# A change to a kernel

A Trainium2 kernel in Tile. Each change is traced through the code before it is run; then its result is given, and at the end why.

## The inputs

From the reference program:

~~~python
kernel_name = 'mk_adaln_attn_ffn_d1_seqx_r4_54a91e'
~~~

The reference program's inputs, by name, type and shape:

~~~text
x: float32 [32, 256, 256]
cond_1024: float32 [32, 256]
L0_cond_W1: float32 [256, 256]
L0_cond_b1: float32 [256]
L0_cond_W2: float32 [256, 256]
L0_cond_b2: float32 [256]
L0_attn_Wq: float32 [256, 256]
L0_attn_Wk: float32 [256, 256]
L0_attn_Wv: float32 [256, 256]
L0_attn_Wo: float32 [256, 256]
L0_cond2_base_layer: float32 [256, 256]
L0_cond2_w1: float32 [256, 256]
L0_cond2_b1: float32 [256]
L0_cond2_w2: float32 [256, 4096]
L0_cond2_b2: float32 [4096]
L0_cond2_ln_g: float32 [256]
L0_cond2_ln_b: float32 [256]
L0_ffn_ln1_weight: float32 [256]
L0_ffn_ln1_bias: float32 [256]
L0_ffn_ln2_weight: float32 [256]
L0_ffn_ln2_bias: float32 [256]
L0_ffn_qkv_weight: float32 [384, 256]
L0_ffn_proj_weight: float32 [256, 256]
L0_ffn_router_weight: float32 [256, 8]
L0_ffn_moe_w1: float32 [8, 256, 512]
L0_ffn_moe_w2: float32 [8, 512, 256]
~~~

## The kernel

This version passes the check below. Parts that the changes do not touch are left out, as marked.

~~~python
import math
from contextlib import ExitStack
import concourse.bass as bass
import concourse.tile as tile
from concourse import mybir
from concourse.masks import make_identity
from concourse._compat import with_exitstack
F32 = mybir.dt.float32
I32 = mybir.dt.int32
BF16 = mybir.dt.bfloat16
AF = mybir.ActivationFunctionType
ALU = mybir.AluOpType
AX = mybir.AxisListType
PSUM = bass.MemoryType.PSUM
DRAM = bass.MemoryType.DRAM
P = 128
S = 32
T = 256
D = 256
RANK = 8
NKV, QPK, HD = 4, 4, 16
NE, FF = 8, 512
NTOK = S * T
NJ = NTOK // P
NSG = NJ // 4
CAP = int(math.ceil(NTOK * 2 / NE * 1.25))
BLK = 256
SURE = CAP // T
PACK = NJ // 4
NR = 3 * 4 * SURE
EARLYB = 11
NB = 2 * NTOK // BLK + NE - 1 + EARLYB - 8
PLANS = (54, 62, NB)
AHEAD = 20
HALF = 2.3
EARLY = 3
IDBASE = 96 * 128
DR = D + NE
X1, X2, RS, NM, WX = 0, DR, 2 * DR, 2 * DR + 1, 2 * DR + 2
NEG = -3.0e38
EPS = 1e-5
@with_exitstack
def block_kernel(ctx: ExitStack, tc: tile.TileContext, a: dict, out: bass.AP):
    nc = tc.nc
    const = ctx.enter_context(tc.tile_pool(name="const", bufs=1))
    dram = ctx.enter_context(tc.tile_pool(name="dram", bufs=1, space=DRAM))
    xx_d = dram.tile([T, S, WX], F32, name="xx_d")
    z2_d = dram.tile([NTOK, D], F32, name="z2_d")
    res_d = dram.tile([NSG, P, 4 * D], F32, name="res_d")
    y_d = dram.tile([NB * BLK, D], F32, name="y_d")
    ident = const.tile([P, P], F32, name="ident")
    make_identity(nc, ident)
    neghalf = const.tile([P, 4], F32, name="neghalf")
    nc.vector.memset(neghalf, -0.5)
    ones_f = const.tile([P, P], F32, name="ones_f")
    nc.vector.memset(ones_f, 1.0)
    rwp = const.tile([P, 2, NE], F32, name="rwp")
    wp2 = const.tile([P, 2, DR], F32, name="wp2")
    rsum_wb = const.tile([P, 2, NE], F32, name="rsum_wb")
    def load(pool, name, shape, src, eng=None):
        t = pool.tile(shape, F32, name=name)
        (eng or nc.sync).dma_start(out=t, in_=src)
        return t
    def rstd_of(pool, mv, n, parts=P):
        ve = pool.tile([P, n], F32, name="ve")
        nc.gpsimd.tensor_scalar(ve[:parts], mv[:parts, :, 1], EPS, None, ALU.add)
        rs = pool.tile([P, n], F32, name="rs")
        nc.gpsimd.tensor_tensor(rs[:parts], ve[:parts], neghalf[:parts, :n], ALU.pow)
        return rs
    def stats(pool, mv, i, src, parts=P):
        st = pool.tile([P, nc.vector.BN_STATS_DIM], F32, name="st")
        nc.vector.bn_stats(st[:parts], src)
        nc.vector.bn_aggr(mv[:parts, i, :], st[:parts])
    xxp = ctx.enter_context(tc.tile_pool(name="xxp", bufs=EARLY))
    live2 = [{} for _ in range(NSG)]
    def fetch_steps(sg, lo, hi):
        src = xx_d[16 * sg : 16 * sg + 16].rearrange("(j b) s e -> b s j e", j=4)
        for b in range(4):
            nc.sync.dma_start(
                out=live2[sg]["xx"][32 * b + lo : 32 * b + hi], in_=src[b, lo:hi]
            )
    with ExitStack() as c1:
        k1 = c1.enter_context(tc.tile_pool(name="k1", bufs=1))
        w1 = c1.enter_context(tc.tile_pool(name="w1", bufs=2))
        pa = c1.enter_context(tc.tile_pool(name="pa", bufs=2, space=PSUM))
        live = [{} for _ in range(S)]
        def halves(name, src):
            return load(k1, name, [P, 2, src.shape[1]], src.rearrange("(c p) o -> p c o", p=P))
        def load_x(s):
            v = live[s]
            v["xt"] = w1.tile([P, 2, T], F32, name="xt", bufs=4)
            nc.sync.dma_start(out=v["xt"], in_=a["x_t"][s].rearrange("(c p) t -> p c t", p=P))
            v["xs"] = w1.tile([P, 2, D], F32, name="xs", bufs=6)
            nc.sync.dma_start(out=v["xs"], in_=a["x"][s].rearrange("(c p) d -> p c d", p=P))
        cond = load(k1, "cond", [S, D], a["cond"])
        w1t = halves("w1t", a["cond_w1t"])
        vec = load(k1, "vec", [P, 2, 5], a["vec"])
        w2t = halves("w2t", a["cond_w2t"])
        wq, wk = halves("wq", a["wq"]), halves("wk", a["wk"])
        load_x(0)
        wv, wot = halves("wv", a["wv"]), halves("wot", a["wot"])
        load_x(1)
        c2w1 = halves("c2w1", a["c2_w1"])
        c2b2 = load(k1, "c2b2", [P, 2, 2, RANK], a["c2_b2"])
        c2w2 = k1.tile([P, 2, 2, RANK * D], F32, name="c2w2")
        for f in range(2):
            nc.sync.dma_start(
                out=c2w2[:, :, f, :],
                in_=a["c2_w2"].rearrange("(c p) (f o) -> p c f o", p=P, f=2)[:, :, f, :],
            )
            if f == 0:
                load_x(2)
        rw = halves("rw", a["rw"])
        ln = load(const, "ln", [P, 2, 4], a["ln"])
        base_t = halves("base_t", a["base_t"])
        base = k1.tile([P, 2, DR], F32, name="base")
        nc.sync.dma_start(
            out=base[:, :, :D], in_=a["base"].rearrange("(c p) o -> p c o", p=P)
        )
        nc.sync.dma_start(out=wp2[:, :, :D], in_=a["wp2"])
        wp2t = load(k1, "wp2t", [P, 2, 2, P], a["wp2t"].rearrange("(c p) g k -> p c g k", p=P))
        cb1, cb2, c2b1, lng, lnb = (vec[:, :, i] for i in range(5))
        gate1 = k1.tile([P, 2, S], F32, name="gate1")
        ab = k1.tile([P, 2, 2, S, 2, 32], F32, name="ab")
        nc.gpsimd.memset(ab, 0.0)
        m_qk = k1.tile([P, 2, D], F32, name="m_qk")
        w_vo = k1.tile([P, 2, D], F32, name="w_vo")
        cmask = k1.tile([P, 3, P], F32, name="cmask")
        nc.gpsimd.memset(cmask, 0.0)
        for blk in (0, 2):
            nc.gpsimd.affine_select(
                out=cmask[:, blk, :], in_=cmask[:, blk, :], compare_op=ALU.is_ge,
                fill=NEG, base=0, pattern=[[-1, P]], channel_multiplier=1,
            )
        def dense(w, src):
            ps = pa.tile([P, 2, S], F32, name="ps_d", tag="b")
            for m in range(2):
                for c in range(2):
                    nc.tensor.matmul(
                        ps[:, m, :], lhsT=w[:, c, m * P : (m + 1) * P], rhs=src[:, c, :],
                        start=(c == 0), stop=(c == 1),
                    )
            return ps
        def turned(src):
            ps = pa.tile([P, 2, S], F32, name="ps_c", tag="d")
            for c in range(2):
                nc.tensor.transpose(ps[:, c, :], src[:, c * P : (c + 1) * P], ident[:S, :S])
            return ps
        def gates():
            cond_t = k1.tile([P, 2, S], F32, name="cond_t")
            nc.vector.tensor_copy(cond_t, turned(cond))
            ps = dense(w1t, cond_t)
            pre = k1.tile([P, 2, S], F32, name="pre")
            sg = k1.tile([P, 2, S], F32, name="sg")
# ... lines 155 to 159 left out
            hid = k1.tile([P, 2, S], F32, name="hid")
# ... lines 161 to 167 left out
        def folded(dst, lhs, rhs, scale):
            ps = pa.tile([P, 2, D], F32, name="ps_w", tag="c")
            for m in range(2):
                for c in range(2):
                    nc.tensor.matmul(
                        ps[:, m, :], lhsT=lhs[:, c, m * P : (m + 1) * P], rhs=rhs[:, c, :],
                        start=(c == 0), stop=(c == 1),
                    )
            nc.vector.tensor_scalar(dst, ps, scale, None, ALU.mult)
        def condition():
            mv = k1.tile([P, 1, 2], F32, name="mv")
            stats(k1, mv, 0, cond, S)
            rs = rstd_of(k1, mv, 1, S)
            zc = k1.tile([S, D], F32, name="zc")
# ... lines 182 to 185 left out
            ae_t = k1.tile([P, 2, S], F32, name="ae_t")
# ... lines 187 to 192 left out
            hg = k1.tile([P, 2, S], F32, name="hg")
            for c in range(2):
                nc.scalar.activation(hg[:, c, :], ps[:, c, :], AF.Gelu, bias=c2b1[:, c : c + 1])
            return hg
        def factors(hg, f, m):
            pf = pa.tile([P, RANK, S], F32, name="ps_f", tag="d")
# ... lines 199 to 210 left out
        brt = k1.tile([P, S // 2, NE], F32, name="brt")
        def routed():
            rwb = k1.tile([P, 2, 2, NE], F32, name="rwb")
# ... lines 214 to 219 left out
            p_b = pa.tile([P, 2, NE], F32, name="p_b", tag="d")
# ... lines 221 to 227 left out
            p_r = pa.tile([P, S // 2, NE], F32, name="p_r", tag="d")
# ... lines 229 to 235 left out
            nc.vector.tensor_copy(brt, p_r)
            return rwb
        def routed2(rwb):
            p_w = pa.tile([P, 2, NE], F32, name="p_w", tag="d")
# ... lines 240 to 246 left out
            p_c = pa.tile([P, 2, NE], F32, name="p_c", tag="d")
# ... lines 248 to 252 left out
        def turn_factors(s):
            p_ab = pa.tile([P, 2, 2, P], F32, name="p_ab", tag="d")
# ... lines 255 to 261 left out
            abt = w1.tile([P, 4 * P + NE], F32, name="abt")
# ... lines 263 to 265 left out
        def scale_y(s):
            v = live[s]
            yt = v["yt"] = w1.tile([P, 2, T], F32, name="yt")
            for c in range(2):
                nc.scalar.activation(
                    yt[:, c, :], v["xt"][:, c, :], AF.Copy, scale=gate1[:, c, s : s + 1]
                )
        def project(s):
            v = live[s]
            yt = v["yt"]
            p_z = pa.tile([P, 2, T], F32, name="p_z", tag="b")
# ... lines 277 to 282 left out
            zt = v["zt"] = w1.tile([P, 2, T], F32, name="zt")
            nc.vector.tensor_copy(zt, p_z)
            p_v = pa.tile([P, 2, D], F32, name="p_v", tag="c")
# ... lines 286 to 291 left out
            vs = v["vs"] = w1.tile([P, 2, D], F32, name="vs")
            nc.scalar.copy(vs, p_v)
        def layers(s):
            v = live[s]
            layer = v["layer"] = w1.tile([P, 2, DR], F32, name="layer")
            ps = [pa.tile([P, DR], F32, name=f"p_l{m}", tag="d") for m in range(2)]
            for m in range(2):
                q = slice(32 * (2 * (s % 2) + m), 32 * (2 * (s % 2) + m) + RANK)
                nc.tensor.matmul(
                    ps[m], lhsT=v["abt"][q, m * P : (m + 1) * P], rhs=v["abt"][q, 2 * P :],
                    start=True, stop=True,
                )
            for m in range(2):
                nc.vector.tensor_tensor(layer[:, m, :], ps[m], base[:, m, :], ALU.add)
        rows = []
        for i in range(3):
            t = k1.tile([P, 2, WX], F32, name=f"o12_{i}")
            nc.gpsimd.memset(t[:, :, D:DR], 0.0)
            rows.append(t)
        def softmax(s):
            v = live[s]
            yt, zt = v["yt"], v["zt"]
            p_s = pa.tile([P, 3, P], F32, name="p_s", tag="b")
# ... lines 315 to 324 left out
            sc = v["sc"] = w1.tile([P, 3, P], F32, name="sc")
            nc.vector.tensor_tensor(sc, p_s, cmask, ALU.add)
            nmax = w1.tile([P, 2], F32, name="nmax")
            nc.vector.tensor_reduce(nmax[:, 0:1], sc[:, 0, :], AX.X, ALU.max, negate=True)
            nc.vector.tensor_reduce(nmax[:, 1:2], sc[:, 1:3, :], AX.XY, ALU.max, negate=True)
            ssum = w1.tile([P, 2], F32, name="ssum")
# ... lines 331 to 335 left out
            rsum = v["rsum"] = w1.tile([P, 2], F32, name="rsum")
            nc.vector.reciprocal(rsum, ssum)
        def transpose_p(s):
            v = live[s]
            p_t = pa.tile([P, 3, P], F32, name="p_t", tag="a")
            for blk in range(3):
                nc.tensor.transpose(p_t[:, blk, :], v["sc"][:, blk, :], ident)
            pt = v["pt"] = w1.tile([P, 3, P], F32, name="pt")
            nc.scalar.copy(pt, p_t)
        def attend(s):
            v = live[s]
            pt, vs = v["pt"], v["vs"]
            p_o = pa.tile([P, 2, D], F32, name="p_o", tag="c")
            nc.tensor.matmul(p_o[:, 0, :], lhsT=pt[:, 0, :], rhs=vs[:, 0, :], start=True, stop=True)
            for t in range(2):
# ... lines 351 to 353 left out
                )
            o12 = v["o12"] = rows[s % 3]
            for t in range(2):
                nc.vector.scalar_tensor_tensor(
# ... lines 358 to 360 left out
        def transpose_x1(s):
            v = live[s]
            p_y = pa.tile([P, 2, T], F32, name="p_y", tag="a")
            for c in range(2):
                for t in range(2):
                    nc.tensor.transpose(
                        p_y[:, c, t * P : (t + 1) * P], v["o12"][:, t, c * P : (c + 1) * P],
                        ident,
                    )
            x1t = v["x1t"] = w1.tile([P, 2, T], F32, name="x1t")
            nc.scalar.copy(x1t, p_y)
        def low_rank(s):
            v = live[s]
            o12 = v["o12"]
            mv = w1.tile([P, 2, 2], F32, name="mv1")
            for t in range(2):
                p_2 = pa.tile([P, DR], F32, name="p_2", tag="c")
                for c in range(2):
                    nc.tensor.matmul(
                        p_2, lhsT=v["x1t"][:, c, t * P : (t + 1) * P],
                        rhs=v["layer"][:, c, :], start=(c == 0), stop=(c == 1),
                    )
                nc.vector.tensor_tensor(o12[:, t, X2:RS], p_2, o12[:, t, :DR], ALU.add)
                stats(w1, mv, t, o12[:, t, X2 : X2 + D])
            rs = rstd_of(w1, mv, 2)
            nc.gpsimd.tensor_copy(o12[:, :, RS], rs)
            nm = w1.tile([P, 2], F32, name="nm")
            nc.gpsimd.tensor_tensor(nm, mv[:, :, 0], rs, ALU.mult)
            nc.gpsimd.tensor_scalar(o12[:, :, NM], nm, -1.0, None, ALU.mult)
            nc.gpsimd.dma_start(
                out=xx_d[:, s, :].rearrange("(t p) e -> p t e", p=P), in_=o12
            )
# ... lines 393 to 398 left out
        for s in range(S + 1):
# ... lines 400 to 411 left out
            if s == 5:
                bothp = const.tile([P, 1 + NE * NJ], BF16, name="both")
                both = bothp[:, 1:].rearrange("p (e j) -> p e j", e=NE)
                nc.vector.memset(bothp[:, 0:1], 0.0)
                fresh = const.tile([P, NE, NJ], BF16, name="fresh")
                nc.vector.memset(fresh, 1.0)
                nc.vector.memset(fresh[:, :, 0], 0.0)
                scale_g = const.tile([P, NSG], F32, name="scale_g")
# ... lines 420 to 424 left out
                rev = const.tile([P, NE], F32, name="rev")
# ... lines 426 to 429 left out
                def bf(name, src):
                    t = const.tile(src.shape, BF16, name=name)
                    nc.vector.tensor_copy(t, src)
                    return t
                with tc.tile_pool(name="cst", bufs=1) as cst:
                    same = cst.tile([P, 4, S], F32, name="same")
                    lowb = cst.tile([P, 4, S], F32, name="lowb")
# ... lines 437 to 446 left out
                    lows = cst.tile([P, 4, S], F32, name="lows")
# ... lines 448 to 454 left out
                    ones = cst.tile([P, P], F32, name="ones")
                    nc.vector.memset(ones, 1.0)
                    lowp = cst.tile([P, P], F32, name="lowp")
                    nc.gpsimd.affine_select(
                        out=lowp, in_=ones, compare_op=ALU.is_gt, fill=0.0, base=0,
                        pattern=[[1, P]], channel_multiplier=-1,
                    )
                    icolf = cst.tile([P, P], F32, name="icolf")
                    nc.gpsimd.iota(
                        icolf, pattern=[[1, P]], base=0, channel_multiplier=0,
                        allow_small_or_imprecise_dtypes=True,
                    )
                    same = bf("same_b", same).rearrange("p b s -> p (b s)")
                    lowb = bf("lowb_b", lowb).rearrange("p b s -> p (b s)")
                    lows = bf("lows_b", lows).rearrange("p b s -> p (b s)")
                    ones = bf("ones_b", ones)
                    lowp = bf("lowp_b", lowp)
                    irowf = cst.tile([P, 2 * NB], F32, name="irowf")
                    nc.gpsimd.iota(
                        irowf, pattern=[[1, 2 * NB]], base=0, channel_multiplier=0,
                        allow_small_or_imprecise_dtypes=True,
                    )
                    icol = bf("icol_b", icolf.unsqueeze(2).to_broadcast([P, P, 8]))
                    irow = bf("irow_b", irowf)
                freshg = const.tile([P, NE, NSG + 1], BF16, name="freshg")
                nc.vector.memset(freshg, 1.0)
                nc.vector.memset(freshg[:, :, 0], 0.0)
                freshg = freshg.rearrange("p e g -> p (e g)")
                freshc = const.tile([P, NE, PACK], BF16, name="freshc")
                nc.vector.memset(freshc, 1.0)
                nc.vector.memset(freshc[:, :, 0], 0.0)
                rowbits = const.tile([P, NJ], I32, name="rowbits")
                nc.gpsimd.iota(rowbits, pattern=[[P, NJ]], base=IDBASE, channel_multiplier=1)
                nc.vector.tensor_scalar(rowbits, rowbits, 16, None, ALU.logical_shift_left)
                rb2 = const.tile([P, NJ, 2], BF16, name="rb2")
                nc.vector.tensor_copy(
                    rb2, rowbits.bitcast(F32).unsqueeze(2).to_broadcast([P, NJ, 2])
                )
                rb2c = const.tile([P, PACK, 2], BF16, name="rb2c")
                for q in range(3):
                    for b in range(4):
                        r = SURE * (4 * q + b)
                        nc.sync.dma_start(
                            out=rb2c[r : r + SURE],
                            in_=rb2[32 * b : 32 * b + SURE, PACK * q : PACK * (q + 1)],
                        )
                prow = const.tile([P, 1], F32, name="prow")
                nc.gpsimd.iota(
                    prow, pattern=[[0, 1]], base=0, channel_multiplier=1,
                    allow_small_or_imprecise_dtypes=True,
                )
                prow_s = const.tile([P, 1], F32, name="prow_s")
                nc.vector.tensor_scalar(prow_s, prow, float(BLK), None, ALU.mult)
                wqkv = load(const, "wqkv", [P, 2, 384], a["wqkv"].rearrange("(c p) m -> p c m", p=P))
                kmask = const.tile([P, 2, 2], F32, name="kmask")
                nc.vector.tensor_reduce(
                    kmask.rearrange("p g b -> p b g"),
                    ident.rearrange("p (h b g d) -> p b g h d", h=2, b=2, g=2), AX.XY, ALU.add,
                )
                nc.vector.tensor_scalar(kmask, kmask, 1.0 / math.sqrt(HD), None, ALU.mult)
                tmask = const.tile([P, 2, S], F32, name="tmask")
                nc.gpsimd.memset(tmask, 0.0)
                vbd = []
                for i in range(5):
                    vb = const.tile([P, NKV, 4, HD + 1], F32, name=f"vbd{i}")
                    nc.vector.memset(vb, 0.0)
                    vbd.append(vb)
                for b in range(4):
                    q = slice(32 * b, 32 * b + 32)
                    for vb in vbd:
                        nc.vector.memset(vb[q, :, b, HD:], 1.0)
                    nc.gpsimd.affine_select(
                        out=tmask[q], in_=tmask[q], compare_op=ALU.is_ge, fill=NEG, base=0,
                        pattern=[[0, 2], [-1, S]], channel_multiplier=1,
                    )
            if s == 29:
                for sg in range(EARLY):
                    live2[sg]["xx"] = xxp.tile([P, 4, WX], F32, name="xx")
                    fetch_steps(sg, 0, 28)
            if s > 0:
                transpose_x1(s - 1)
            if 0 < s < S - 1:
                scale_y(s + 1)
            if s > 0:
                low_rank(s - 1)
            if s < S:
                transpose_p(s)
            if s + 1 < S:
                project(s + 1)
            if s < S and s % 2 == 0:
                turn_factors(s)
            if s < S:
                layers(s)
                attend(s)
    keep = ctx.enter_context(tc.tile_pool(name="keep", bufs=1))
    ln1w, ln1b, ln2w, ln2b = (ln[:, :, i] for i in range(4))
    wall = keep.tile([P, NE, 2, FF * 2], F32, name="wall")
    hot1 = keep.tile([P, NE, NJ], BF16, name="hot1")
    prob = keep.tile([P, NJ, 2], F32, name="prob")
    gap = keep.tile([P, NJ], F32, name="gap")
    yrow = keep.tile([P, NJ, 2], I32, name="yrow")
    src_row = keep.tile([P, NB, 2], I32, name="src_row")
    eids = [keep.tile([1, P], I32, name=f"eid{i}") for i in range(2)]
    plan = keep.tile([P, 1], I32, name="plan")
    logits = keep.tile([P, NJ, NE], F32, name="logits")
    hot1c = keep.tile([P, NE, PACK], BF16, name="hot1c")
    bothc = keep.tile([P, 2 + NE * PACK], BF16, name="bothc")
    slots1 = keep.tile([P, NJ, 2], F32, name="slots1")
    in1 = keep.tile([P, NE, 3 * PACK], BF16, name="in1")
    other = keep.tile([P, NE, 3 * PACK], BF16, name="other")
    nc.gpsimd.memset(slots1, 0.0)
    nc.gpsimd.memset(in1, 0.0)
    nc.gpsimd.memset(bothc[:, :2], 0.0)
    ep = ctx.enter_context(tc.tile_pool(name="ep", bufs=1))
    xts = [ep.tile([P, 2, BLK], F32, name=f"xt{i}") for i in range(2)]
    hts = [ep.tile([P, 4, BLK], F32, name=f"ht{i}") for i in range(2)]
    yss = [ep.tile([P, 2, D], F32, name=f"ys{i}") for i in range(2)]
    warm = ep.tile([P, 1], F32, name="warm")
    o2 = ctx.enter_context(tc.tile_pool(name="o2", bufs=2))
    ereg = nc.vector.alloc_register("ereg")
    xgs, wcs = [], []
    def gather(n):
        for h in range(2):
            nc.gpsimd.indirect_dma_start(
                out=xgs[n % 4][:, h, :], out_offset=None,
                in_=z2_d[: 3 * PACK * P, :] if n < EARLYB else z2_d[:, :],
                in_offset=bass.IndirectOffsetOnAxis(ap=src_row[:, n, h : h + 1], axis=0),
            )
    def weights(n):
        eid, at_ = (eids[0], n) if n < EARLYB else (eids[1], n - EARLYB)
        nc.vector.load(ereg, eid[0:1, at_ : at_ + 1], bass_reorder=False)
        e = nc.vector.snap(ereg, min_val=0, max_val=NE - 1)
        nc.vector.tensor_copy(
            wcs[n % 2].rearrange("p a f -> p (a f)"),
            wall[:, bass.ds(e, 1), :, :].rearrange("p e a f -> p (e a f)"),
        )
    def turn_in(n, ps):
        for c in range(2):
            for h in range(2):
                nc.tensor.transpose(
                    ps[:, c, h, :], xgs[n % 4][:, h, c * P : (c + 1) * P], ident
                )
        for c in range(2):
            nc.vector.tensor_scalar(
                xts[n % 2][:, c, :], ps[:, c].rearrange("p h s -> p (h s)"),
                ln2w[:, c : c + 1], ln2b[:, c : c + 1], ALU.mult, ALU.add,
            )
    def hidden(n, f2, ps):
        we1 = wcs[n % 2][:, 0].rearrange("p (c f) -> p c f", c=2)
        for i in range(2):
            f = 2 * f2 + i
            for c in range(2):
                nc.tensor.matmul(
                    ps[:, i, :], lhsT=we1[:, c, f * P : (f + 1) * P],
                    rhs=xts[n % 2][:, c, :], start=(c == 0), stop=(c == 1),
                )
        nc.scalar.activation(
            hts[n % 2][:, 2 * f2 : 2 * f2 + 2, :], ps, AF.Gelu_apprx_tanh
        )
    def result(n, ps):
        we2 = wcs[n % 2][:, 1].rearrange("p (c d) -> p c d", c=4)
        for h in range(2):
            for f in range(4):
                nc.tensor.matmul(
                    ps[:, h, :], lhsT=hts[n % 2][:, f, h * P : (h + 1) * P],
                    rhs=we2[:, f, :], start=(f == 0), stop=(f == 3),
                )
        nc.scalar.copy(yss[n % 2], ps)
        nc.sync.dma_start(
            out=y_d[BLK * n : BLK * (n + 1), :].rearrange("(p h) d -> p h d", h=2),
            in_=yss[n % 2],
        )
    todo = []
    def advance(us):
        while todo and us > 0:
            cost = next(todo[0], "end")
            if cost == "end":
                todo.pop(0)
            elif cost is None:
                break
            else:
                us -= cost
    order = ctx.enter_context(ExitStack())
    order.enter_context(tc.manual_schedule())
    with ExitStack() as c2:
        w2 = c2.enter_context(tc.tile_pool(name="w2", bufs=2))
        pb = c2.enter_context(tc.tile_pool(name="pb", bufs=2, space=PSUM))
        tiles = [{} for _ in range(NJ)]
        def transposed(src, dst, c, w, b):
            ps = pb.tile([P, 4 * P], F32, name="ps_n", tag="a")
            for j in range(4):
                nc.tensor.transpose(
                    ps[:, j * P : (j + 1) * P], src[:, j, c * P : (c + 1) * P], ident
                )
            nc.scalar.activation(
                dst[:, c, :], ps, AF.Identity, bias=b[:, c : c + 1], scale=w[:, c : c + 1]
            )
        def fetch(sg):
            if sg < EARLY:
                return fetch_steps(sg, 28, S)
            v = live2[sg]
            v["xx"] = (w2 if sg % 4 == EARLY else xxp).tile(
                [P, 4, WX], F32, name="xx", bufs=1 if sg % 4 == EARLY else EARLY
            )
            nc.sync.dma_start(
                out=v["xx"],
                in_=xx_d[16 * sg : 16 * sg + 16].rearrange("(j b) s e -> (b s) j e", j=4),
            )
        def normalise(sg, j):
            v = live2[sg]
            if j == 0:
                v["z"] = w2.tile([P, 4, D], F32, name="z")
            nc.scalar.activation(
                v["z"][:, j, :], v["xx"][:, j, X2 : X2 + D], AF.Identity,
                bias=v["xx"][:, j, NM : NM + 1], scale=v["xx"][:, j, RS : RS + 1],
            )
        def turn(sg, c):
            v = live2[sg]
            if c == 0:
                v["lnt"] = w2.tile([P, 2, 4 * P], F32, name="lnt")
            transposed(v["z"], v["lnt"], c, ln1w, ln1b)
        def project(n):
            v, j = tiles[n], n % 4
            ps = pb.tile([P, 384], F32, name="p_qkv", tag="q")
            for c in range(2):
                nc.tensor.matmul(
                    ps, lhsT=live2[n // 4]["lnt"][:, c, j * P : (j + 1) * P],
                    rhs=wqkv[:, c, :], start=(c == 0), stop=(c == 1),
                )
            qk = v["qk"] = w2.tile([P, 10, S], F32, name="qk", bufs=3)
            nc.vector.transpose(qk.rearrange("p n s -> p (n s)"), ps[:, :320])
            vb = vbd[n % 5]
            for b in range(4):
                q = slice(32 * b, 32 * b + 32)
                nc.scalar.copy(
                    vb[q, :, b, :HD], ps[q, 320:].rearrange("p (g d) -> p g d", g=NKV)
                )
            kb = v["kb"] = w2.tile([P, 2, 4, S], F32, name="kb", bufs=3)
            nc.gpsimd.tensor_tensor(
                kb, qk[:, 8:, :].unsqueeze(2).to_broadcast([P, 2, 4, S]),
                kmask.rearrange("p g b -> p (g b)").unsqueeze(1).unsqueeze(3)
                .to_broadcast([P, 2, 4, S]),
                ALU.mult,
            )
        def scores(n):
            v = tiles[n]
            p_s = v["p_s"] = pb.tile([P, 2, 4 * P], F32, name="p_sc", tag="s", bufs=1)
            for gp in range(2):
                for h in range(2):
                    q = slice(64 * h, 64 * h + 64)
                    nc.tensor.matmul(
                        p_s[:, h, P * gp : P * (gp + 1)],
                        lhsT=v["qk"][q, 4 * gp : 4 * gp + 4, :].rearrange("p h s -> p (h s)"),
                        rhs=v["kb"][q, gp].rearrange("p n t -> p (n t)"), start=True, stop=True,
                    )
        def mask(n):
            v = tiles[n]
            p_s = v["p_s"]
            sc = v["sc"] = w2.tile([P, 16, S], F32, name="sc2", bufs=3)
            hgt = [P, 2, 4, 2 * S]
            nc.vector.tensor_tensor(
                sc.rearrange("p (g h b) t -> p h g (b t)", g=4, h=2),
                p_s[:, :, : 2 * P].rearrange("p h (g t) -> p h g t", g=4),
                tmask.rearrange("p b t -> p (b t)").unsqueeze(1).unsqueeze(1).to_broadcast(hgt),
                ALU.add,
            )
            mx = w2.tile([P, 16], F32, name="mx", bufs=3)
            nc.vector.tensor_reduce(mx, sc, AX.X, ALU.max)
            nc.gpsimd.tensor_tensor(
                sc, sc, mx.unsqueeze(2).to_broadcast([P, 16, S]), ALU.subtract
            )
        def turn_scores(n):
            v = tiles[n]
            ps = pb.tile([P, NKV, P], F32, name="ps_t", tag="a")
            for g in range(NKV):
                nc.tensor.transpose(
                    ps[:, g, :], v["sc"][:, 4 * g : 4 * g + 4, :].rearrange("p b t -> p (b t)"),
                    ident,
                )
            v["pt"] = w2.tile([P, NKV, P], F32, name="pt2")
            nc.scalar.activation(v["pt"], ps, AF.Exp)
        def values(n):
            v = tiles[n]
            p_a = pb.tile([P, 2, 4, 2, HD + 1], F32, name="p_av", tag="v", bufs=1)
# ... lines 739 to 744 left out
            rsm = w2.tile([P, 16], F32, name="rsm")
            nc.vector.reciprocal(rsm, pa16[:, :, HD])
            av = w2.tile([P, 16, HD], F32, name="av")
# ... lines 748 to 750 left out
            ao = v["ao"] = w2.tile([P, 2, P], F32, name="ao")
# ... lines 752 to 754 left out
        def output(n):
            v, j = live2[n // 4], n % 4
            xx = v["xx"]
            if j == 0:
                v["h1"] = o2.tile([P, 4, DR], F32, name="h1", bufs=3)
                v["mv2"] = o2.tile([P, 4, 2], F32, name="mv2")
                v["res"] = o2.tile([P, 4, D], F32, name="res", bufs=3)
                for w, o in ((a["moe_w1"], 0), (a["moe_w2"], 1)):
                    if n % 8 == 0:
                        c = 2 if o == 0 else 4
                        nc.sync.dma_start(
                            out=wall[:, n // 8, o, :].rearrange("p (c f) -> p c f", c=c),
                            in_=w[n // 8].rearrange("(c p) f -> p c f", p=P),
                        )
            h1 = v["h1"][:, j, :]
            p_p = pb.tile([P, DR], F32, name="p_pr", tag="p", bufs=1)
            for gp in range(2):
# ... lines 772 to 774 left out
                )
            nc.vector.tensor_tensor(h1, p_p, xx[:, j, X2:RS], ALU.add)
            nc.gpsimd.tensor_tensor(v["res"][:, j, :], h1[:, :D], xx[:, j, :D], ALU.add)
            stats(w2, v["mv2"], j, h1[:, :D])
        def normalise2(sg):
            v = live2[sg]
            rs2 = rstd_of(o2, v["mv2"], 4)
            nm2 = o2.tile([P, 4], F32, name="nm2")
            nc.gpsimd.tensor_tensor(nm2, v["mv2"][:, :, 0], rs2, ALU.mult)
            nc.gpsimd.tensor_scalar(nm2, nm2, -1.0, None, ALU.mult)
            v["rs2"], v["nm2"] = rs2, nm2
        def rows2(sg, j):
            v = live2[sg]
            nc.scalar.activation(
                v["h1"][:, j, :D], v["h1"][:, j, :D], AF.Identity, bias=v["nm2"][:, j : j + 1],
                scale=v["rs2"][:, j : j + 1],
            )
        def judge(sg):
            v = live2[sg]
            rs2, nm2 = v["rs2"], v["nm2"]
            je = [P, 4, NE]
            lg = logits[:, 4 * sg : 4 * sg + 4, :]
            of_mean = o2.tile(je, F32, name="of_mean")
# ... lines 798 to 808 left out
        def store(sg):
            v = live2[sg]
            nc.sync.dma_start(
                out=z2_d[4 * P * sg : 4 * P * (sg + 1), :].rearrange("(j p) d -> p j d", p=P),
                in_=v["h1"][:, :, :D],
            )
            nc.sync.dma_start(
                out=res_d[sg], in_=v["res"].rearrange("p j d -> p (j d)")
            )
        def route(first, n):
# ... lines 819 to 821 left out
            def tmp(name, shape):
                return o2.tile([P, 16] + shape, F32, name=name)[:, :n]
            def over_e(t):
                return t.unsqueeze(2).to_broadcast(je)
            revb = rev.unsqueeze(1).to_broadcast(je)
            hots = [
                hot1[:, :, js].rearrange("p e j -> p j e"),
                o2.tile([P, 16, NE], BF16, name="r_hot")[:, :n],
            ]
            left, val = lg, []
            cost = 0.22 if n > 8 else 0.19
            for k in range(2):
                vk = tmp(f"r_v{k}", [])
# ... lines 835 to 859 left out
        def at(i, first, f, *args):
            sg = (i - first) // 4
            if (i - first) % 4 == 0 and 0 <= sg < NSG:
                f(sg, *args)
        def by_expert(t):
            return t[:, : NE * PACK].rearrange("p (e j) -> p e j", e=NE)
        def packed(q):
            yield from route(PACK * q, PACK)
            for b in range(4):
                r = SURE * (4 * q + b)
                for t, u in ((both, by_expert(bothc[:, 2:])), (hot1, hot1c)):
                    nc.sync.dma_start(
                        out=u[r : r + SURE],
                        in_=t[32 * b : 32 * b + SURE, :, PACK * q : PACK * (q + 1)],
                    )
        def early():
            yield None
            mem = w2.tile([P, 4, D], F32, name="z").rearrange("p a b -> p (a b)")
            used = [0]
            def cut(n, dtype=F32):
                words = n if dtype is not BF16 else (n + 1) // 2
                t = mem[:, used[0] : used[0] + words]
                used[0] += words
                return (t if dtype is F32 else t.bitcast(dtype))[:, :n]
            ej = [NR, NE, PACK]
            def over_j(t):
                return t[:NR].unsqueeze(2).to_broadcast(ej)
            prec = cut(NE * PACK, BF16)
            chosen = bothc[:, 2:]
# ... lines 889 to 895 left out
            ps = pb.tile([P, 4 * P], F32, name="ps_c", tag="a")
# ... lines 897 to 949 left out
            none, col = cut(n2), cut(2 * n2, BF16)
            where, pi, ci, hi = (cut(n2, I32) for _ in range(4))
            part = cut(n2, BF16)
            nc.vector.tensor_scalar(
# ... lines 954 to 958 left out
            )
            split(pi[:NR], ci[:NR], hi[:NR], part[:NR], col[:NR], where[:NR])
            yield 0.9
            for q in range(3):
                for b in range(4):
                    r, rows = SURE * (4 * q + b), slice(32 * b, 32 * b + SURE)
                    js = slice(PACK * q, PACK * (q + 1))
                    nc.sync.dma_start(
                        out=slots1[rows, js, :].rearrange("p j k -> p (j k)"),
                        in_=slots[r : r + SURE],
                    )
                    nc.sync.dma_start(
                        out=in1[rows, :, js], in_=by_expert(inc)[r : r + SURE]
                    )
            late, cnt, cnti = cut(NE), cut(1), cut(1, I32)
# ... lines 974 to 994 left out
            ps = pb.tile([P, 4 * P], F32, name="p_c2", tag="q")
# ... lines 996 to 1003 left out
        def columns(out, col, n):
            k = col.shape[1] // 2
            dims = [col.shape[0], k, n // 2, 2]
            nc.vector.tensor_tensor(
                out.rearrange("p (k n h) -> p k n h", k=k, h=2),
                irow[: dims[0], :n].rearrange("p (n h) -> p n h", h=2).unsqueeze(1)
                .to_broadcast(dims),
                col.rearrange("p (k h) -> p k h", h=2).unsqueeze(2).to_broadcast(dims),
                ALU.is_equal,
            )
        def numbered(rows, bits):
            k = bits.shape[1]
            rows = rows.rearrange("p (k n h) -> p k n h", k=k, h=2)
            nc.vector.tensor_tensor(
                rows, rows, bits.unsqueeze(2).to_broadcast(rows.shape), ALU.mult
            )
        def split(pi, ci, hi, part, col, where):
            nc.vector.tensor_scalar(
                pi, where, 1, P - 1, ALU.logical_shift_right, ALU.bitwise_and
# ... lines 1023 to 1026 left out
            )
            nc.vector.tensor_scalar(hi, where, 1, 0, ALU.bitwise_and, ALU.bitwise_or)
            dims = [*ci.shape, 2]
            nc.vector.tensor_tensor(
                col.rearrange("p (k h) -> p k h", h=2), ci.unsqueeze(2).to_broadcast(dims),
                hi.unsqueeze(2).to_broadcast(dims), ALU.add,
            )
        def rows_of(table, tab, rows):
            nc.vector.tensor_scalar(tab, table.bitcast(I32), 16, None, ALU.logical_shift_right)
            nc.vector.tensor_scalar(
                rows.rearrange("p n h -> p (n h)"), tab, IDBASE, 0, ALU.subtract, ALU.max
            )
        def experts_of(late, cnt, cnti, diag, i=0, ps=None):
# ... lines 1040 to 1046 left out
            if ps is None:
                ps = pb.tile([P, 4 * P], F32, name="p_eid", tag="a")
# ... lines 1049 to 1051 left out
        for i in range(-13, NJ + 1):
# ... lines 1053 to 1062 left out
            if 0 <= i < NJ:
                values(i)
            advance(0.2 if i < 3 * PACK + 2 else 1.4)
            if i == NJ:
                hidden(0, 0, pb.tile([P, 2, BLK], F32, name="ps_h", tag="a"))
            if 0 <= i - 1 < NJ:
                output(i - 1)
            if i == NJ:
                hidden(0, 1, pb.tile([P, 2, BLK], F32, name="ps_h", tag="a"))
            if 0 <= i + 2 < NJ:
                scores(i + 2)
            if i == NJ - 1:
                turn_in(0, pb.tile([P, 2, 2, P], F32, name="ps_x0", tag="q"))
# ... lines 1076 to 1091 left out
            if i == NJ - 3:
                while not begun:
                    advance(99)
                room = [xxp.tile([P, 4, WX], F32, name="xx") for _ in range(3)]
# ... lines 1096 to 1106 left out
    pc = ctx.enter_context(tc.tile_pool(name="pc", bufs=1, space=PSUM))
    p_x = pc.tile([P, 2, 2, P], F32, name="ps_xt")
    p_hs = [pc.tile([P, 2, BLK], F32, name=f"ps_h{i}") for i in range(2)]
    p_ys = [pc.tile([P, 2, D], F32, name=f"ps_y{i}") for i in range(2)]
    with tc.tile_pool(name="rt", bufs=1) as rt, tc.tile_pool(
        name="rw", bufs=4
    ) as rwk, tc.tile_pool(name="rt_ps", bufs=1, space=PSUM) as rps:
        ej = [P, NE, NJ]
        flat = "p g e -> p (g e)"
        def t1(name, n=NSG, dtype=F32):
            return rt.tile([P, n, NE], dtype, name=name)
        def by_tile(t):
            return t.rearrange("p g e -> p e g").unsqueeze(3).to_broadcast([P, NE, NSG, 4])
        def over_j(t):
            return t.unsqueeze(3).to_broadcast([P, NE, NSG, 4])
        def earlier(name, src):
            t = rt.tile(ej, BF16, name=name)
            nc.vector.tensor_tensor_scan(
                t.rearrange("p e j -> p (e j)"), src[:, :-1],
                fresh.rearrange("p e j -> p (e j)"), 0.0, ALU.add, ALU.mult,
            )
            return t
        def rest():
            pre = earlier("pre", bothp)
            yield 1.2
            tot = rt.tile([P, NE], BF16, name="tot")
            nc.vector.tensor_tensor(tot, pre[:, :, NJ - 1], both[:, :, NJ - 1], ALU.add)
            keptp = rt.tile([P, 1 + NE * NJ], BF16, name="kept")
# ... lines 1135 to 1137 left out
            p_row = rps.tile(ej, F32, name="p_row", tag="long")
# ... lines 1139 to 1144 left out
            for js, t in ((slice(0, 3 * PACK), other), (slice(3 * PACK, NJ), both)):
                nc.vector.scalar_tensor_tensor(
                    kept[:, :, js], p_row[:, :, js], float(CAP),
                    t if t is other else t[:, :, js], ALU.is_lt, ALU.mult,
                )
            yield 0.75
# ... lines 1151 to 1153 left out
            p_run = rps.tile([P, NSG + 1, NE], F32, name="p_run", tag="small")
# ... lines 1155 to 1164 left out
            p_rank = rps.tile(ej, F32, name="p_rank")
# ... lines 1166 to 1192 left out
            cand = rt.tile([P, 1 + NE * (NSG + 1)], F32, name="cand")
# ... lines 1194 to 1199 left out
            last = rt.tile([P, NE, NSG + 1], F32, name="last")
# ... lines 1201 to 1204 left out
            jump = rt.tile([P, NE, NSG], F32, name="jump")
# ... lines 1206 to 1208 left out
            slot = rt.tile(ej, F32, name="slot")
# ... lines 1210 to 1230 left out
            slots = rt.tile([P, n2], F32, name="slots")
            slotk = slots.rearrange("p (j k) -> p j k", k=2)
            sums = rt.tile([P, NJ], F32, name="sums")
# ... lines 1234 to 1237 left out
            of_k = rt.tile(ej, F32, name="of_k")
# ... lines 1239 to 1245 left out
            none = rt.tile([P, n2], F32, name="none")
# ... lines 1247 to 1249 left out
            where = rt.tile([P, n2], I32, name="where")
            nc.vector.scalar_tensor_tensor(where, slots, -1.0, none, ALU.add, ALU.add)
            part = rt.tile([P, n2], BF16, name="part")
            col = rt.tile([P, 2 * n2], BF16, name="col")
            ints = [rt.tile([P, n2], I32, name=f"int{i}") for i in range(3)]
            split(*ints, part, col, where)
            yield 1.7
            late = rt.tile([P, NSG * NE], F32, name="late")
# ... lines 1258 to 1260 left out
            yield from experts_of(
                late, rt.tile([P, 1], F32, name="cnt"), rt.tile([P, 1], I32, name="cnti"),
                rt.tile([P, P], BF16, name="diag"), 1,
                rps.tile([P, P], F32, name="p_eid", tag="small"),
            )
            nbc = 2 * (NB - EARLYB)
            p_tab = rps.tile([P, nbc], F32, name="p_tab", tag="long")
            ready = []
            for g in range(n2 // 8 + 1):
# ... lines 1270 to 1276 left out
                if g < n2 // 8:
                    oh = rwk.tile([P, P, 8], BF16, name="oh")
# ... lines 1279 to 1283 left out
                    wid = rwk.tile([P, 8, nbc], BF16, name="wid")
# ... lines 1285 to 1287 left out
                    for j in range(4):
                        w = wid[:, 2 * j : 2 * j + 2].rearrange("p i n -> p (i n)")
                        if j == 3 and g % 2:
                            numbered(w, rb2[:, 4 * g + j : 4 * g + j + 1])
                        else:
                            nc.scalar.activation(
                                w, w, AF.Copy,
# ... lines 1295 to 1297 left out
                    ready.append((oh, wid, g))
                    if g % 2 or g == n2 // 8 - 1:
                        yield None
            rows_of(p_tab, rt.tile([P, nbc], I32, name="tab"), src_row[:, EARLYB:, :])
            begun.append(True)
            yield 0.6
            over = rt.tile([P, NSG], F32, name="over")
# ... lines 1305 to 1308 left out
            most = rt.tile([P, 1], F32, name="most")
            nc.vector.tensor_reduce(most, over, AX.X, ALU.max)
            small = rt.tile([P, len(PLANS) - 1], F32, name="small")
# ... lines 1312 to 1317 left out
            half = rt.tile([P, NJ], F32, name="half")
# ... lines 1319 to 1324 left out
            moved = rt.tile([P, n2], F32, name="moved")
# ... lines 1326 to 1337 left out
        for n in range(AHEAD):
            if n:
                for f2 in range(2):
                    hidden(n, f2, p_hs[f2])
            else:
                at(65, 5, normalise2)
                at(66, 6, judge)
# ... lines 1345 to 1372 left out
    def experts(count, ready, w3):
        groups = [{} for _ in range(NSG)]
        def fetch_rows(j):
            g, i = j // 4, j % 4
            v = groups[g]
            if i == 0:
                v["rs"] = w3.tile([P, 4, D], F32, name="rs")
                nc.sync.dma_start(
                    out=v["rs"].rearrange("p j d -> p (j d)"), in_=res_d[g]
                )
            upto = ready[g] * BLK
            for k in range(2):
                yg = v[i, k] = w3.tile([P, D], F32, name=f"yg{k}", bufs=8)
# ... lines 1386 to 1389 left out
        def combine(j):
            g, i = j // 4, j % 4
            v = groups[g]
            if i == 0:
                v["ot"] = w3.tile([P, 4, D], F32, name="ot")
            for k in range(2):
                nc.vector.scalar_tensor_tensor(
                    v["ot"][:, i, :], v[i, k], prob[:, j, k : k + 1],
                    v["rs"][:, i, :] if k == 0 else v["ot"][:, i, :], ALU.mult, ALU.add,
                )
            if i == 3:
                for b in range(4):
                    nc.sync.dma_start(
                        out=out_v[b, :, 4 * g : 4 * g + 4, :],
                        in_=v["ot"][32 * b : 32 * b + 32],
                    )
        fetched, due = 0, []
        for n in range(AHEAD, count):
# ... lines 1408 to 1417 left out
            for _ in range(2):
                if fetched < NJ and ready[fetched // 4] <= n:
                    fetch_rows(fetched)
                    due.append((n + 2, fetched))
                    fetched += 1
        while due or fetched < NJ:
            while fetched < NJ and len(due) < 8:
                fetch_rows(fetched)
# ... lines 1426 to 1428 left out
    def arm(count, ready):
        with tc.tile_pool(name="w3", bufs=2) as w3, tc.manual_schedule():
            experts(count, ready, w3)
    which = nc.values_load(plan[0:1, 0:1], min_val=0, max_val=len(PLANS) - 1)
    with ExitStack() as elses:
        for i, count in enumerate(PLANS):
            if i == len(PLANS) - 1:
                arm(count, [min(EARLYB + 4 * g + 11, NB) for g in range(NSG)])
            else:
                with tc.If(which == i) as cmp:
                    arm(count, [AHEAD + (count - AHEAD) * (g + 1) // NSG for g in range(NSG)])
                elses.enter_context(cmp.Else())
def _layout(i):
    import numpy as np
    def col(v):
        return v.reshape(2, P).T
    w2 = i["L0_cond2_w2"].reshape(D, 2, D, RANK).transpose(0, 1, 3, 2).reshape(D, 2 * RANK * D)
    b2 = i["L0_cond2_b2"].reshape(2, 2, P, RANK).transpose(2, 0, 1, 3)
# ... lines 1447 to 1449 left out
    wp = i["L0_ffn_proj_weight"].reshape(D, 2, 2, QPK, HD).transpose(3, 2, 4, 1, 0)
    return {
        "x": i["x"], "x_t": i["x"].transpose(0, 2, 1), "cond": i["cond_1024"],
        "cond_w1t": i["L0_cond_W1"].T, "cond_w2t": i["L0_cond_W2"].T,
# ... lines 1454 to 1467 left out
def kernel(**inputs):
# ... lines 1469 to 1473 left out
    for name, v in _layout({k: np.asarray(v) for k, v in inputs.items()}).items():
        v = np.ascontiguousarray(v)
        arrays[f"in_{name}_dram"] = v
        args[name] = nc.dram_tensor(
            f"in_{name}_dram", v.shape, mybir.dt.from_np(v.dtype), kind="ExternalInput"
        ).ap()
    out = nc.dram_tensor("out_0_dram", (S, T, D), F32, kind="ExternalOutput").ap()
    with tile.TileContext(nc) as tc:
        block_kernel(tc, args, out)
    r = run_bass_kernel_spmd(nc, [arrays], core_ids=[0])
    return r.results[0]["out_0_dram"]
~~~

## The check

Each version is built for the chip and then run in the instruction-level simulator with its race detector on. The run must end, and the outputs must be finite and agree with the reference within bounds. A version can fail by a data race, a semaphore race, a deadlock, NaN or inf, wrong values, a read of memory that it has not written, or a refusal by the build. The simulator fills memory that was never written with NaN and refuses most reads of bytes that still belong to an earlier tile. Tile gives a tile its slot at its first write; tiles of one tag take their slots in the order in which the code first writes them, while other ready work may be reordered; a deadlock over slots is found when the kernel is built.

## Change 1, to the kernel above

~~~diff
--- before.py
+++ after.py
@@ -73,10 +73,10 @@
         nc.vector.bn_aggr(mv[:parts, i, :], st[:parts])
     xxp = ctx.enter_context(tc.tile_pool(name="xxp", bufs=EARLY))
     live2 = [{} for _ in range(NSG)]
-    def fetch_steps(sg, lo, hi):
+    def fetch_steps(sg, lo, hi, eng=None):
         src = xx_d[16 * sg : 16 * sg + 16].rearrange("(j b) s e -> b s j e", j=4)
         for b in range(4):
-            nc.sync.dma_start(
+            (eng or nc.sync).dma_start(
                 out=live2[sg]["xx"][32 * b + lo : 32 * b + hi], in_=src[b, lo:hi]
             )
     with ExitStack() as c1:
@@ -537,6 +537,16 @@
                 scale_y(s + 1)
             if s > 0:
                 low_rank(s - 1)
+            if s == S:
+                fetch_steps(0, 28, S - 1, nc.scalar)
+                for sg in range(EARLY):
+                    for b in range(4):
+                        (nc.sync if b % 2 else nc.scalar).dma_start(
+                            out=live2[sg]["xx"][32 * b + S - 1 : 32 * (b + 1)],
+                            in_=rows[(S - 1) % 3][16 * sg + b : 16 * (sg + 1) : 4, 0, :],
+                        )
+                    if sg + 1 < EARLY:
+                        fetch_steps(sg + 1, 28, S - 1, nc.scalar)
             if s < S:
                 transpose_p(s)
             if s + 1 < S:
@@ -651,7 +661,7 @@
             )
         def fetch(sg):
             if sg < EARLY:
-                return fetch_steps(sg, 28, S)
+                return
             v = live2[sg]
             v["xx"] = (w2 if sg % 4 == EARLY else xxp).tile(
                 [P, 4, WX], F32, name="xx", bufs=1 if sg % 4 == EARLY else EARLY
~~~

### Trace

1. The diff, hunk by hunk.
   - `fetch_steps` gains `eng=None`. Its four DMAs per call go to `(eng or nc.sync)`, writing `live2[sg]["xx"]` from `xx_d`.
   - At `s == S`, after `low_rank(s - 1)`, the kernel issues `fetch_steps(sg, 28, S - 1, nc.scalar)` for sg 0..2. It also issues 12 DMAs from `rows[(S - 1) % 3]` to partition 32b+31 of each early `xx`, alternating scalar and sync.
   - `fetch(sg)` for `sg < EARLY` now returns without issuing anything.

2. Which callers see the new parameter? The call at `s == 29`, `fetch_steps(sg, 0, 28)`, passes no engine and stays on sync. The calls at `s == S` pass `nc.scalar`. A plain copy F32 to F32 is permitted there: the Trainium skill's DMA page makes SP and ACT the two HWDGE issuers, and it is a cast or accumulate that needs GpSimd. Nothing is cast.

3. Is each early `xx` fully written? The tile is [128, 4, 530], with partition 32b+s. The first call covers s = 0..27 and the new call s = 28..30 (`28:31`). The row DMA covers `32 * b + S - 1 : 32 * (b + 1)`. For b=0 that is 31:32, for b=1 it is 63:64, and for b=3 it is 127:128. Per b the split is 28 + 3 + 1 = 32, so all 128 partitions are written. `range(EARLY)` gives sg 0, 1, 2. `fetch_steps` runs for 0 before the loop, for 1 after sg=0, for 2 after sg=1, and `sg + 1 < EARLY` stops it at sg=2. No early group is missed.

4. Does the direct copy pick the right tokens? `xx_d` takes step s from `o12` through `"(t p) e -> p t e"`, so token 128t+p sits at partition p, half t. `fetch_steps` reads `"(j b) s e -> b s j e"` with j=4, so element j of partition (b, s) is token 16sg+4j+b.
   - sg=0, b=0: the slice `0:16:4` gives partitions 0, 4, 8, 12, which are tokens for j=0..3.
   - sg=1, b=2: `18:32:4` gives 18, 22, 26, 30. The formula gives 16+4j+2, the same.
   - sg=2, b=3: `35:48:4` gives 35, 39, 43, 47. All are below 128, so half 0 is the right half.

   Each slice has four members, in the order of j.

5. Is it the right row buffer? `attend` sets `v["o12"] = rows[s % 3]`. For s=31 that is rows[1], and `(S - 1) % 3` is 31 % 3 = 1. `rows` inside `early` and `numbered` is a local name there, so the list is not rebound. No `attend` runs at s=32 because of `if s < S`, so rows[1] keeps step 31.

6. Are all 530 columns of rows[1] final at the new read?
   - Columns D:DR were zeroed by `nc.gpsimd.memset(t[:, :, D:DR], 0.0)`.
   - Columns 0:D come from `attend(31)`, issued at s=31. Its `scalar_tensor_tensor` is partly left out.
   - X2:RS comes from `nc.vector.tensor_tensor(o12[:, t, X2:RS], ...)`.
   - RS and NM come from the two gpsimd writes to `o12[:, :, RS]` and `o12[:, :, NM]`.

   All of the latter are in `low_rank(31)`, which the loop calls at s=32 just before the new block. The reads follow the writes in the traced program, and Tile's access history adds the waits on Vector and GpSimd. Width is WX = 264+264+2 = 530 on both sides.

7. Can the scalar-queue reads of `xx_d` overtake the row stores? The stores for s = 28, 29, 30 are gpsimd DMAs issued by `low_rank` at loop trips 29, 30, 31. Being on another queue gives no order, and the skill's DMA page says only the completion semaphore does. `xx_d` is a tile of the `dram` pool, so the read-after-write is tracked and the scalar DMA waits for full completion. Step 31 is not read from DRAM for sg < 3. It is still stored for sg >= 3, whose `fetch` is unchanged.

8. Do the new writes overlap one another or the old ones? The written partitions are 32b..32b+27, 32b+28..32b+30 and 32b+31, disjoint for each b. Later `normalise` and `output` read the whole row group of `v["xx"]`. The tile handle is the same, so their waits cover DMAs from both scalar and sync.

9. What waits went with the removed fetch? The old sync DMAs of 28..31 under the manual schedule ordered the readers after the last rows. Their replacements write the same tile earlier in the program, so readers depend on those. The allocation `xxp.tile(..., name="xx")` precedes them at s == 29, and no slot changes hands between s=29 and s=32.

10. Can the source be overwritten while the 12 DMAs are in flight? rows[1] lives in `k1`, which closes with `c1`, and `keep` may then occupy those bytes. Release of a tile depends on all its accessors, the DMAs included. The first writer of a reused slot therefore waits for them.

11. Can the scalar queue deadlock? Its new neighbours are the `nc.scalar.copy` of `transpose_x1(31)` before it and the scalar work of `c2` after it. The DMA waits on gpsimd stores of steps 28..30 and on `low_rank(31)`. Those need `x1t`, copied by scalar in `transpose_x1(31)`, traced earlier. The new DMAs' producers all precede them and none depends on a later scalar instruction. No cycle forms.

12. Are the operands of the row copy legal? The source is [4, 530] with a leading step of four partitions. The destination is [1, 4, 530] in one partition. Partitions are stepped in dim 0 only on the SBUF source, and the later destination step of 530 elements stays inside the row of 2120. This is the form the skill's DMA rules allow; the mis-addressing case needs a non-leading partition step. Slowest non-1 dims are 4 and 4, and Tile supplies the waits. Element counts are 2120 on both sides, in the same order. Would the builder demand equal rank, given the leading 1? No printed line shows such a refusal, and the Trainium skill does not say, so this stays as a residual doubt.

13. Space: no tile, tag or PSUM bank is added, so no total changes.

14. Weighing. Coverage, token mapping, buffer index and ordering all close. The riskiest new access is the direct read of `rows[(S - 1) % 3]`; the position after `low_rank(s - 1)` at s = 32, with `rows[s % 3]` in `attend`, closes it. The rank difference in the row DMA is the remaining risk, and its form would be a build refusal. The forecast is a pass.

Verdict before the run: it passes the check (chance of passing: 80 in 100).

### Result

The version passed the check.

## Why change 1 passed

A near version produced NaN or inf:

~~~text
NonfiniteError: xx_d_60 has 2120 nan elements, 33.33333333333333%
~~~

From that version to this one:

~~~diff
--- before.py
+++ after.py
@@ -528,15 +528,4 @@
                         pattern=[[0, 2], [-1, S]], channel_multiplier=1,
                     )
-            if s == S - 1:
-                fetch_steps(0, 28, S - 1, nc.scalar)
-            if s == S:
-                for sg in range(EARLY):
-                    for b in range(4):
-                        (nc.sync if b % 2 else nc.scalar).dma_start(
-                            out=live2[sg]["xx"][32 * b + S - 1 : 32 * (b + 1)],
-                            in_=rows[(S - 1) % 3][16 * sg + b : 16 * (sg + 1) : 4, 0, :],
-                        )
-                    if sg + 1 < EARLY:
-                        fetch_steps(sg + 1, 28, S - 1, nc.scalar)
             if s == 29:
                 for sg in range(EARLY):
@@ -549,4 +538,14 @@
             if s > 0:
                 low_rank(s - 1)
+            if s == S:
+                fetch_steps(0, 28, S - 1, nc.scalar)
+                for sg in range(EARLY):
+                    for b in range(4):
+                        (nc.sync if b % 2 else nc.scalar).dma_start(
+                            out=live2[sg]["xx"][32 * b + S - 1 : 32 * (b + 1)],
+                            in_=rows[(S - 1) % 3][16 * sg + b : 16 * (sg + 1) : 4, 0, :],
+                        )
+                    if sg + 1 < EARLY:
+                        fetch_steps(sg + 1, 28, S - 1, nc.scalar)
             if s < S:
                 transpose_p(s)
~~~

The easiest place to break is the position of the new block relative to `low_rank(s - 1)`. That call finishes columns X2 to WX of `rows[(s - 1) % 3]` and then issues the store of step s-1 to `xx_d`. In the passing version the block runs at `s == S`, after `low_rank(31)`. The stores of steps 28, 29 and 30 were traced at trips 29, 30 and 31, so `fetch_steps(sg, 28, S - 1, nc.scalar)` has a producer for every row it reads. `rows[1]` also holds all of step 31.

The near version called `fetch_steps(0, 28, S - 1, nc.scalar)` at `s == S - 1`, before that trip's `low_rank(30)`. Step 30 had not been stored when it was read. One such DMA moves 3 x 4 x 530 = 6360 elements. One step is 4 x 530 = 2120 of them, exactly the 33.33% NaN in the message.

The deciding rule comes from the language description: Tile derives waits from accesses already traced. A read traced before its writer gets no wait for it and takes the old bytes.

The near version's row copies at `s == S` also preceded `low_rank(31)`. They would have taken step 28's X2, RS and NM values, since 28 % 3 = 31 % 3 = 1. That effect was not run in isolation.

On a chip. No chip run of this version is shown, and a pass in the simulator leaves that open.

The trace in hindsight. The forecast was right. Steps 6 and 7 decided it: step 6 places the row reads after `low_rank(31)`, and step 7 places the stores of steps 28 to 30 at trips 29, 30 and 31. Step 4's mapping and step 3's 28 + 3 + 1 = 32 recount correctly. The doubt left open in step 12, whether the builder accepts a source [4, 530] with a destination [1, 4, 530], is settled: it builds. Step 6 rested partly on the left-out lines of `attend`.

To carry over. When a fetch or a direct copy is moved earlier in a software-pipelined loop, list for each row it reads the trip and the line that writes it, and check that this line is traced before the new read, since Tile adds no wait for a writer that comes later.
